# A change to a kernel

A Trainium2 kernel in Tile for eight cores. Each change is traced through the code before it is run; then its result is given, and at the end why.

## The reference

~~~python
import numpy as np
import jax
import jax.numpy as jnp
def _softmax(x, axis=-1):
    return jax.nn.softmax(x, axis=axis)
def _gelu(x):
    return jax.nn.gelu(x, approximate=True)
def _silu(x):
    return jax.nn.silu(x)
def _sigmoid(x):
    return jax.nn.sigmoid(x)
def _layernorm(x, axis=-1, eps=1e-05):
    m = jnp.mean(x, axis=axis, keepdims=True)
    v = jnp.var(x, axis=axis, keepdims=True)
    return (x - m) / jnp.sqrt(v + eps)
def _scatter_add(tgt, idx, src, axis=0):
    return tgt.at[idx].add(src)
def _segment_sum(src, seg, n):
    return jax.ops.segment_sum(src, seg, n)
kernel_name = 'mk_rec_standalone_d1_rec_r8_39ea29'
def setup_float32(seed: int=0):
    np.random.seed(seed)
    _w = jnp.asarray
    def _rec_inputs():
        import jax
        import jax.numpy as jnp
        _rk = jax.random.key(0)
        r_features = jax.random.uniform(jax.random.fold_in(_rk, 1), (512, 2, 5128), jnp.float32, 0.0, 1)
        r_stm = 0.00782532 + 1.00527 * jax.random.normal(jax.random.fold_in(_rk, 2), (512, 2, 1), jnp.float32)
        return (r_features, r_stm)
    r_features, r_stm = _rec_inputs()
    def _L0_rec_setup():
        import jax, jax.numpy as jnp
        import numpy as np
        B, P, NUM_FEATURES, M = (512, 2, 5128, 512)
        key = jax.random.key(0)
        ks = jax.random.split(key, 8)
        return {'features': jax.random.uniform(ks[0], (B, P, NUM_FEATURES), dtype=jnp.float32), 'stm': jax.random.normal(ks[1], (B, P, 1), dtype=jnp.float32), 'W_ft': jax.random.normal(ks[2], (M, NUM_FEATURES), dtype=jnp.float32) * 0.01, 'b_ft': jax.random.normal(ks[3], (M,), dtype=jnp.float32) * 0.01, 'W1': jax.random.normal(ks[4], (32, 2 * M), dtype=jnp.float32) * 0.05, 'b1': jax.random.normal(ks[5], (32,), dtype=jnp.float32) * 0.05, 'W2': jax.random.normal(ks[6], (1, 32), dtype=jnp.float32) * 0.1, 'b2': jax.random.normal(ks[7], (1,), dtype=jnp.float32) * 0.1}
    _L0_rec_all = _L0_rec_setup()
    _L0_rec_in = {k: v for k, v in _L0_rec_all.items() if k in ('W_ft', 'b_ft', 'W1', 'b1', 'W2', 'b2')}
    del _L0_rec_all
    return {'r_features': r_features, 'r_stm': r_stm, 'L0_rec_W_ft': _L0_rec_in['W_ft'], 'L0_rec_b_ft': _L0_rec_in['b_ft'], 'L0_rec_W1': _L0_rec_in['W1'], 'L0_rec_b1': _L0_rec_in['b1'], 'L0_rec_W2': _L0_rec_in['W2'], 'L0_rec_b2': _L0_rec_in['b2']}
def reference_float32(r_features, r_stm, L0_rec_W_ft, L0_rec_b_ft, L0_rec_W1, L0_rec_b1, L0_rec_W2, L0_rec_b2):
    import jax
    import jax.numpy as jnp
    def _L0_rec_ref(features, stm, W_ft, b_ft, W1, b1, W2, b2):
        import jax, jax.numpy as jnp
        import numpy as np
        B, P, NUM_FEATURES, M = (512, 2, 5128, 512)
        w = jnp.einsum('bpf,mf->bpm', features, W_ft) + b_ft
        accumulator = stm * w
        l1_x = jnp.clip(accumulator, 0.0, 1.0).reshape(features.shape[0], -1)
        l2_x = jnp.clip(l1_x @ W1.T + b1, 0.0, 1.0)
        return l2_x @ W2.T + b2
    y = _L0_rec_ref(r_features, r_stm, L0_rec_W_ft, L0_rec_b_ft, L0_rec_W1, L0_rec_b1, L0_rec_W2, L0_rec_b2)
    return y
_drawn_inputs = setup_float32
def setup_float32(seed=0):
    import zlib
    import numpy as np
    out = dict(_drawn_inputs(seed))
    spreads = {}
    factors = {'L0_rec_b_ft': 2.8}
    for name, (base, spread) in spreads.items():
        noise = np.random.default_rng([zlib.crc32(name.encode()), seed]).standard_normal(out[name].shape)
        drawn = base * np.exp(spread * noise) if base else spread * noise
        out[name] = jnp.asarray(drawn.astype(out[name].dtype))
    for name, factor in factors.items():
        out[name] = (out[name] * factor).astype(out[name].dtype)
    return out
def setup_inputs():
    return {k: jnp.asarray(v).astype(jnp.bfloat16) for k, v in setup_float32(0).items()}
def reference(**inputs):
    out = reference_float32(**{k: v.astype(jnp.float32) for k, v in inputs.items()})
    return jax.tree.map(lambda v: v.astype(jnp.bfloat16), out)
~~~

## The kernel

This version passes the check below.

~~~python
from concourse import bass, mybir
from concourse.libnrt import (
    PhysicalAddress,
    get_dma_mask_from_physical,
    logical_to_physical_core_id,
)
from concourse.masks import make_identity
CHIP = 8
NODE = 128
AX = ("core_a", "core_b", "hbm")
KT = 5
FS = 641
PAIRS = [("A", 4), ("B", 6), ("C", 2)]
STEP = {2 * _j + _s: (_n, _q, _s) for _j, (_n, _q) in enumerate(PAIRS) for _s in range(2)}
STEP[6] = ("s", 1, 0)
def input_shard_spec():
    return {
        "L0_rec_W_ft": (None, AX),
        "r_stm": (AX, None, None),
    }
def _mask(src, dst, n):
    free = get_dma_mask_from_physical(src, dst)
    eng = [e for e in range(16) if free >> e & 1][:n]
    return sum(1 << e for e in eng), len(eng)
def kernel(tc, ins, outs):
    nc = tc.nc
    bf = mybir.dt.bfloat16
    f32 = mybir.dt.float32
    A = mybir.AluOpType
    ET = mybir.EngineType
    RELU = mybir.ActivationFunctionType.Relu
    COPY = mybir.ActivationFunctionType.Copy
    X, W = ins["r_features"], ins["L0_rec_W_ft"]
    Xr = X[:, :, :].rearrange("b p f -> (b p) f")
    out = outs[0]
    with (
        tc.sbuf_pool(name="s", bufs=1) as pool,
        tc.psum_pool(name="ring", bufs=4) as ring,
        tc.psum_pool(name="pone", bufs=1) as pone,
    ):
        wn = pool.tile([128, 4, FS], bf, name="wn")
        xn = [pool.tile([128, 640], bf, name=f"xn{s}") for s in range(2)]
        xp = {n: pool.tile([128, 8, 160], bf, name=f"xp{n}") for n in "BC"}
        xb = pool.tile([128, 4, 160], bf, name="xb")
        xo = pool.tile([128, 640], bf, name="xo")
        wt = pool.tile([128, KT, 512], bf, name="wt")
        xtc = pool.tile([128, KT, 256], bf, name="xtc")
        xt = {i: pool.tile([128, KT, 128], bf, name=f"xt{i}") for i in (0, 1, 2, 3, 6, 7)}
        xt |= {4 + s: xtc[:, :, 128 * s : 128 * s + 128] for s in range(2)}
        part = [pool.tile([128, 512], bf, name=f"part{s}") for s in range(6)]
        part += [pool.tile([128, 256], bf, name=f"part6{h}") for h in range(2)]
        recv = {f"{n}{j}": pool.tile([128, 512], bf, name=f"recv{n}{j}") for n, _ in PAIRS for j in range(2)}
        recv |= {f"s{h}": pool.tile([128, 256], bf, name=f"recvs{h}") for h in range(2)}
        slots = list(recv)
        sums = {n: pool.tile([128, 512], bf, name=f"sum{n}") for n in ("A", "B", "AB", "AC", "all")}
        ident = pool.tile([128, 128], bf, name="ident")
        diag = pool.tile([128, 128], bf, name="diag")
        junk = pool.tile([128, 512], bf, name="junk")
        xlt = pool.tile([9, 128], bf, name="xlt")
        stm_b = pool.tile([9, 128], bf, name="stm_b")
        xl9 = pool.tile([128, 128], bf, name="xl9")
        wl9 = pool.tile([128, 512], bf, name="wl9")
        wlr = pool.tile([1, 512], bf, name="wlr")
        stm_c = pool.tile([128, 1], bf, name="stm_c")
        stm_f = pool.tile([128, 1], f32, name="stm_f")
        w1n = pool.tile([128, 8, 32], bf, name="w1n")
        w1t = pool.tile([128, 8, 32], bf, name="w1t")
        b1r = pool.tile([1, 32], bf, name="b1r")
        b2r = pool.tile([1, 1], bf, name="b2r")
        w2c = pool.tile([32, 1], bf, name="w2c")
        ones = pool.tile([1, 64], bf, name="ones")
        warm = pool.tile([1, 64], bf, name="warm")
        l1 = [pool.tile([128, 128], bf, name=f"l1{h}") for h in range(4)]
        l2 = pool.tile([32, 64], bf, name="l2")
        res = pool.tile([1, 64], bf, name="res")
        clip = pool.tile([128, 128], f32, name="clip")
        one_c = pool.tile([128, 1], f32, name="one_c")
        gat = pool.tile([1, 8, 64], bf, name="gat")
        bank = [pone.tile([128, 512], f32, name=f"bank{h}") for h in range(4)]
        red = [t[:, 0:128] for t in bank]
        with (
            tc.manual_schedule(engines={ET.PE, ET.DVE, ET.Activation, ET.SP, ET.Pool}),
            tc.collective(
                replica_groups=[list(range(8))],
                shared_outs=[r[:] for r in recv.values()] + [gat[:], wl9[0:8, :]],
                sems=6,
            ) as cc,
        ):
            nc.vector.memset(xlt[:], 1.0)
            nc.vector.memset(junk[:], 0.0)
            make_identity(nc, ident[:])
            def xor(p, s):
                return (p | s) - (p & s)
            def load_w(mb, eng):
                eng.dma_start(out=wn[:, mb, :], in_=W[128 * mb : 128 * mb + 128, :])
            load_w(0, nc.scalar)
            load_w(1, nc.scalar)
            pid = nc.sync.partition_id()
            f0 = pid * FS
            pair = ((pid + 4) & 6) * 128
            def load_a(s):
                nc.sync.dma_start(out=xn[s][:], in_=Xr[bass.ds(pair + 128 * s, 128), bass.ds(f0, 640)])
            load_a(0)
            load_w(2, nc.sync)
            load_w(3, nc.sync)
            load_a(1)
            def quarters(dst, row, n):
                for i in range(4):
                    nc.sync.dma_start(
                        out=dst[32 * i : 32 * i + 32],
                        in_=Xr[bass.ds(row, n), bass.ds(f0 + 160 * i, 160)].rearrange("(j b) c -> b j c", b=32),
                    )
            for n, q in PAIRS[1:]:
                quarters(xp[n], xor(pid & 6, q) * 128, 256)
            quarters(xb, xor(pid, 1) * 128, 128)
            nc.sync.dma_start(out=xo[:], in_=Xr[bass.ds(pid * 128, 128), bass.ds(f0, 640)])
            stm = ins["r_stm"][:, :, :].rearrange("b p o -> (b p o)")
            nc.gpsimd.dma_start(out=wlr[:], in_=W[:, 640:641].rearrange("m o -> o m"))
            nc.sync.dma_start(out=stm_b[:], in_=stm.unsqueeze(0).to_broadcast([9, 128]))
            nc.sync.dma_start(
                out=xlt[0:8, :], in_=Xr[bass.ds(pid * 128, 128), 640 : 8 * FS : FS].rearrange("n r -> r n")
            )
            w1v = ins["L0_rec_W1"][:, :].rearrange("n (c i a) -> i n c a", i=4, a=32)
            for i in range(4):
                nc.sync.dma_start(out=w1n[32 * i : 32 * i + 32], in_=w1v[i])
            nc.sync.dma_start(out=wl9[9:32, :], in_=junk[9:32, :])
            nc.sync.dma_start(out=wl9[8:9, :], in_=ins["L0_rec_b_ft"][:].unsqueeze(0))
            nc.sync.dma_start(out=b1r[:], in_=ins["L0_rec_b1"][:].unsqueeze(0))
            nc.sync.dma_start(out=b2r[:], in_=ins["L0_rec_b2"][:].unsqueeze(0))
            nc.sync.dma_start(out=w2c[:], in_=ins["L0_rec_W2"][:, :].rearrange("o k -> k o"))
            nc.vector.memset(ones[:], 1.0)
            nc.vector.memset(one_c[:], 1.0)
            nc.vector.memset(gat[:], 0.0)
            nc.vector.memset(wl9[32:64, :], 0.0)
            nc.vector.memset(wl9[64:128, :], 0.0)
            nc.vector.memset(xl9[:], 0.0)
            nc.scalar.copy(warm[:], ones[:])
            idle = ring.tile([128, 512], f32, name="acc")
            for w in (512, 512, 512, 512, 256):
                nc.tensor.matmul(idle[:, 0:w], lhsT=junk[:, 0:128], rhs=junk[:, 0:w], start=True, stop=True)
            def transposes(src, dst, spec):
                v = src[:, 0:640].rearrange("p (c k) -> p k c", k=KT)
                for t, ks, copy in spec:
                    t = t[:].bitcast(bf)[:, 0 : 128 * len(ks)].rearrange("p (k c) -> p k c", c=128)
                    for k in ks:
                        nc.tensor.transpose(t[:, k - ks[0], :], v[:, k], ident[:])
                    copy(dst[:, ks[0] : ks[-1] + 1, :], t)
            def wcols(mb):
                return wt[:, :, 128 * mb : 128 * mb + 128]
            def dve_xpose(dst, src):
                v = src.rearrange("p j (a k) -> p k j a", k=KT)
                for k in range(KT):
                    nc.vector.transpose(dst[:, k, :], v[:, k])
            def acc():
                return ring.tile([128, 512], f32, name="acc")
            def mm(a, i, lo=0, hi=512):
                for k in range(KT):
                    nc.tensor.matmul(a, lhsT=xt[i][:, k, :], rhs=wt[:, k, lo:hi], start=k == 0, stop=k == KT - 1)
            def into_red(src, lo, dg, mb, last=False):
                nc.tensor.matmul(
                    red[mb], lhsT=src[:, lo : lo + 128], rhs=dg, start=False, stop=last, skip_group_check=True
                )
            sem = {n: cc.sems[{"A": 0, "B": 0, "C": 1 + (n == "C1")}.get(n[0], 3 + (n == "s1"))] for n in slots}
            cnt = {}
            def send(steps):
                for arm in tc.SwitchCoreId([ET.Pool], n=2 * NODE):
                    par = arm.node_id_4 & 1
                    rank = arm.logical % CHIP
                    base = arm.logical % NODE - rank
                    src = arm.pa.phys % NODE
                    for i in steps:
                        n, q, s = STEP[min(i, 6)]
                        if n == "s":
                            to, slot = rank ^ 1, f"s{i - 6}"
                        else:
                            to, slot = ((rank & 6) ^ q) + s, f"{n}{rank & 1}"
                        dst = logical_to_physical_core_id(base + to, par, trn_type="TRN2")
                        pa = PhysicalAddress.from_phys(dst)
                        mask, cnt[slot] = _mask(src, dst, 8 if q & 4 else 16)
                        cc.remote_dma(
                            recv[slot][:], part[i][:], remote_sem=sem[slot],
                            pid=pa.pnc, routing_id=pa.rid, dma_engine_mask=mask,
                        )
            def arrived(*names):
                cc.wait_inc(sem[names[0]], sum(cnt[n] for n in names), acquire=[recv[n][:] for n in names])
            def add(dst, x, y):
                nc.vector.tensor_tensor(dst[:], x[:], y[:], op=A.add)
            vcopy, scopy = nc.vector.tensor_copy, nc.scalar.copy
            lo, hi, full = range(0, 2), range(2, 5), range(0, 5)
            transposes(wn[:, 0, :], wcols(0), [(bank[0], full, vcopy)])
            transposes(wn[:, 1, :], wcols(1), [(bank[1], full, scopy)])
            transposes(xn[0], xt[0], [(bank[3], lo, scopy), (bank[2], hi, vcopy)])
            transposes(wn[:, 2, :], wcols(2), [(bank[0], full, vcopy)])
            transposes(wn[:, 3, :], wcols(3), [(bank[1], lo, scopy), (bank[3], hi, vcopy)])
            a = acc()
            mm(a[:, 0:256], 0, 0, 256)
            transposes(xn[1], xt[1], [(bank[2], lo, scopy), (bank[0], hi, vcopy)])
            mm(a[:, 256:512], 0, 256, 512)
            nc.scalar.copy(part[0][:], a[:])
            cc.remote_dma_broadcast_einops(
                wl9[0:8, :], wlr[:], remote_sem=cc.sems[0], repeat="R p f -> S (R p) f"
            )
            nc.gpsimd.dma_start(out=stm_c[:], in_=stm.unsqueeze(1))
            for i in (2, 3):
                dve_xpose(xt[i], xp["B"][:, 4 * i - 8 : 4 * i - 4, :])
            dve_xpose(xtc, xp["C"][:])
            for i in range(1, 4):
                a = acc()
                mm(a[:], i)
                nc.scalar.copy(part[i][:], a[:])
            dve_xpose(xt[6], xb[:])
            for i in range(4, 6):
                a = acc()
                mm(a[:], i)
                nc.scalar.copy(part[i][:], a[:])
                if i == 4:
                    nc.scalar.copy(stm_f[:], stm_c[:])
                    nc.scalar.activation(diag[:], ident[:], COPY, scale=stm_f[:, 0:1])
            v = xo[:].rearrange("p (c k) -> p k c", k=KT)
            for k in range(KT):
                t = bank[k // 4][:, 128 * (k % 4) : 128 * (k % 4) + 128]
                nc.tensor.matmul(t, lhsT=v[:, k], rhs=diag[:], start=True, stop=True)
            scopy(xt[7][:, 0:4, :], bank[0][:].rearrange("p (k c) -> p k c", c=128))
            scopy(xt[7][:, 4, :], bank[1][:, 0:128])
            for h in range(2):
                a = acc()
                mm(a[:, 0:256], 6, 256 * h, 256 * h + 256)
                nc.scalar.copy(part[6 + h][:], a[:, 0:256])
            send(range(8))
            first = ("A0", "A1", "B0", "B1")
            cc.wait_inc(
                sem["A0"], 16 + sum(cnt[n] for n in first), acquire=[recv[n][:] for n in first] + [wl9[0:8, :]]
            )
            for n in ("C0", "C1", "s0", "s1"):
                arrived(n)
            for t in part[4:]:
                nc.gpsimd.memset(t[0:1, 0:1], 0.0)
            add(sums["A"], recv["A0"], recv["A1"])
            add(sums["B"], recv["B0"], recv["B1"])
            add(sums["AB"], sums["A"], sums["B"])
            nc.vector.tensor_tensor(xl9[0:9, :], xlt[:], stm_b[:], op=A.mult)
            add(sums["AC"], sums["AB"], recv["C0"])
            for h in range(2):
                c = slice(256 * h, 256 * h + 256)
                nc.vector.tensor_tensor(sums["all"][:, c], sums["AC"][:, c], recv[f"s{h}"][:], op=A.add)
            nc.vector.transpose(w1t[:].rearrange("p c n -> p (c n)"), w1n[:].rearrange("p c n -> p (c n)"))
            ps2 = acc()[0:32, 0:64]
            ps3 = acc()[0:1, 0:64]
            def own(mb, ks):
                for k in ks:
                    nc.tensor.matmul(
                        red[mb], lhsT=wt[:, k, 128 * mb : 128 * mb + 128], rhs=xt[7][:, k, :],
                        start=k == 0, stop=False, skip_group_check=True,
                    )
            def received(mb):
                into_red(recv["C1"], 128 * mb, diag[:], mb)
                into_red(sums["all"], 128 * mb, diag[:], mb, True)
                if mb == 0:
                    nc.scalar.activation(clip[:], red[mb], RELU, bias=one_c[:], scale=-1.0)
                    nc.scalar.activation(l1[mb][:], clip[:], RELU, bias=one_c[:], scale=-1.0)
                else:
                    nc.vector.tensor_scalar(l1[mb][:], red[mb], 0.0, 1.0, op0=A.max, op1=A.min)
            def layer1(mb):
                for p in range(2):
                    nc.tensor.matmul(
                        ps2, lhsT=w1t[:, 4 * p + mb, :], rhs=l1[mb][:, p::2],
                        start=False, stop=(mb == 3 and p == 1),
                    )
            for mb in range(3):
                own(mb, full)
            for mb in range(3):
                into_red(wl9, 128 * mb, xl9[:], mb)
            own(3, range(0, 3))
            for mb in range(3):
                received(mb)
            own(3, range(3, 5))
            into_red(wl9, 384, xl9[:], 3)
            received(3)
            nc.tensor.matmul(ps2, lhsT=b1r[:], rhs=ones[:], start=True, stop=False)
            nc.tensor.matmul(ps3, lhsT=b2r[:], rhs=ones[:], start=True, stop=False)
            for mb in (1, 2, 0, 3):
                layer1(mb)
            nc.vector.tensor_scalar(l2[:], ps2, 0.0, 1.0, op0=A.max, op1=A.min)
            nc.tensor.matmul(ps3, lhsT=w2c[:], rhs=l2[:], start=False, stop=True)
            nc.vector.tensor_copy(res[:], ps3)
            for arm in tc.SwitchCoreId([ET.Pool], n=2 * NODE):
                par = arm.node_id_4 & 1
                rank = arm.logical % CHIP
                base = arm.logical % NODE - rank
                dst = logical_to_physical_core_id(base, par, trn_type="TRN2")
                pa = PhysicalAddress.from_phys(dst)
                mask, n = _mask(arm.pa.phys % NODE, dst, 16)
                mask &= -mask
                cc.remote_dma(
                    gat[:, rank, :], res[:], remote_sem=cc.sems[5],
                    pid=pa.pnc, routing_id=pa.rid, dma_engine_mask=mask,
                )
            for arm in tc.SwitchCoreId([ET.Pool], n=2 * NODE):
                if arm.logical % CHIP == 0:
                    cc.wait_inc(cc.sems[5], 8, acquire=[gat[:]])
        nc.sync.dma_start(out=out[:, :].rearrange("(x n) o -> x (n o)", x=1), in_=gat[:].rearrange("p r n -> p (r n)"))
~~~

## The check

Each version is built for the chip and then run in the instruction-level simulator with its race detector on. The run must end, and the outputs must be finite and agree with the reference within bounds. A version can fail by a data race, a semaphore race, a deadlock, NaN or inf, wrong values, a read of memory that it has not written, or a refusal by the build. The simulator fills memory that was never written with NaN and refuses most reads of bytes that still belong to an earlier tile. Tile gives a tile its slot at its first write; tiles of one tag take their slots in the order in which the code first writes them, while other ready work may be reordered; a deadlock over slots is found when the kernel is built.

## Change 1, to the kernel above

~~~diff
--- before.py
+++ after.py
@@ -66,16 +66,18 @@
         w1n = pool.tile([128, 8, 32], bf, name="w1n")
         w1t = pool.tile([128, 8, 32], bf, name="w1t")
         b1r = pool.tile([1, 32], bf, name="b1r")
-        b2r = pool.tile([1, 1], bf, name="b2r")
-        w2c = pool.tile([32, 1], bf, name="w2c")
+        b2r = pool.tile([64, 1], bf, name="b2r")
+        b2f = pool.tile([64, 1], f32, name="b2f")
+        w2c = pool.tile([64, 32], bf, name="w2c")
         ones = pool.tile([1, 64], bf, name="ones")
         warm = pool.tile([1, 64], bf, name="warm")
         l1 = [pool.tile([128, 128], bf, name=f"l1{h}") for h in range(4)]
-        l2 = pool.tile([32, 64], bf, name="l2")
-        res = pool.tile([1, 64], bf, name="res")
+        l2 = pool.tile([64, 32], f32, name="l2")
+        l2w = pool.tile([64, 32], f32, name="l2w")
+        res = pool.tile([64, 1], bf, name="res")
         clip = pool.tile([128, 128], f32, name="clip")
         one_c = pool.tile([128, 1], f32, name="one_c")
-        gat = pool.tile([1, 8, 64], bf, name="gat")
+        gat = nc.dram_tensor("gat", [8, 64], bf)
         bank = [pone.tile([128, 512], f32, name=f"bank{h}") for h in range(4)]
         red = [t[:, 0:128] for t in bank]
         with (
@@ -126,11 +128,10 @@
             nc.sync.dma_start(out=wl9[9:32, :], in_=junk[9:32, :])
             nc.sync.dma_start(out=wl9[8:9, :], in_=ins["L0_rec_b_ft"][:].unsqueeze(0))
             nc.sync.dma_start(out=b1r[:], in_=ins["L0_rec_b1"][:].unsqueeze(0))
-            nc.sync.dma_start(out=b2r[:], in_=ins["L0_rec_b2"][:].unsqueeze(0))
-            nc.sync.dma_start(out=w2c[:], in_=ins["L0_rec_W2"][:, :].rearrange("o k -> k o"))
+            nc.sync.dma_start(out=b2r[:], in_=ins["L0_rec_b2"][:].unsqueeze(0).to_broadcast([64, 1]))
+            nc.sync.dma_start(out=w2c[:], in_=ins["L0_rec_W2"][:, :].to_broadcast([64, 32]))
             nc.vector.memset(ones[:], 1.0)
             nc.vector.memset(one_c[:], 1.0)
-            nc.vector.memset(gat[:], 0.0)
             nc.vector.memset(wl9[32:64, :], 0.0)
             nc.vector.memset(wl9[64:128, :], 0.0)
             nc.vector.memset(xl9[:], 0.0)
@@ -240,12 +241,12 @@
             add(sums["AB"], sums["A"], sums["B"])
             nc.vector.tensor_tensor(xl9[0:9, :], xlt[:], stm_b[:], op=A.mult)
             add(sums["AC"], sums["AB"], recv["C0"])
+            nc.vector.tensor_copy(b2f[:], b2r[:])
             for h in range(2):
                 c = slice(256 * h, 256 * h + 256)
                 nc.vector.tensor_tensor(sums["all"][:, c], sums["AC"][:, c], recv[f"s{h}"][:], op=A.add)
             nc.vector.transpose(w1t[:].rearrange("p c n -> p (c n)"), w1n[:].rearrange("p c n -> p (c n)"))
-            ps2 = acc()[0:32, 0:64]
-            ps3 = acc()[0:1, 0:64]
+            ps2 = acc()[0:64, 0:32]
             def own(mb, ks):
                 for k in ks:
                     nc.tensor.matmul(
@@ -263,7 +264,7 @@
             def layer1(mb):
                 for p in range(2):
                     nc.tensor.matmul(
-                        ps2, lhsT=w1t[:, 4 * p + mb, :], rhs=l1[mb][:, p::2],
+                        ps2, lhsT=l1[mb][:, p::2], rhs=w1t[:, 4 * p + mb, :],
                         start=False, stop=(mb == 3 and p == 1),
                     )
             for mb in range(3):
@@ -276,26 +277,27 @@
             own(3, range(3, 5))
             into_red(wl9, 384, xl9[:], 3)
             received(3)
-            nc.tensor.matmul(ps2, lhsT=b1r[:], rhs=ones[:], start=True, stop=False)
-            nc.tensor.matmul(ps3, lhsT=b2r[:], rhs=ones[:], start=True, stop=False)
+            nc.tensor.matmul(ps2, lhsT=ones[:], rhs=b1r[:], start=True, stop=False)
             for mb in (1, 2, 0, 3):
                 layer1(mb)
             nc.vector.tensor_scalar(l2[:], ps2, 0.0, 1.0, op0=A.max, op1=A.min)
-            nc.tensor.matmul(ps3, lhsT=w2c[:], rhs=l2[:], start=False, stop=True)
-            nc.vector.tensor_copy(res[:], ps3)
+            with nc.allow_low_precision("one rounding of a product summed in f32"):
+                nc.vector.tensor_tensor_reduce(
+                    l2w[:], l2[:], w2c[:], scale=1.0, scalar=b2f[:, 0:1], op0=A.mult, op1=A.add, accum_out=res[:]
+                )
             for arm in tc.SwitchCoreId([ET.Pool], n=2 * NODE):
                 par = arm.node_id_4 & 1
                 rank = arm.logical % CHIP
                 base = arm.logical % NODE - rank
                 dst = logical_to_physical_core_id(base, par, trn_type="TRN2")
                 pa = PhysicalAddress.from_phys(dst)
-                mask, n = _mask(arm.pa.phys % NODE, dst, 16)
-                mask &= -mask
+                mask, _ = _mask(arm.pa.phys % NODE, dst, 8)
                 cc.remote_dma(
-                    gat[:, rank, :], res[:], remote_sem=cc.sems[5],
+                    gat[rank : rank + 1, :].rearrange("o n -> n o"), res[:], remote_sem=cc.sems[5],
                     pid=pa.pnc, routing_id=pa.rid, dma_engine_mask=mask,
                 )
             for arm in tc.SwitchCoreId([ET.Pool], n=2 * NODE):
                 if arm.logical % CHIP == 0:
-                    cc.wait_inc(cc.sems[5], 8, acquire=[gat[:]])
-        nc.sync.dma_start(out=out[:, :].rearrange("(x n) o -> x (n o)", x=1), in_=gat[:].rearrange("p r n -> p (r n)"))
+                    cc.wait_inc(cc.sems[5], 64, acquire=[gat[:]])
+        with tc.If(pid == 0, engines=[ET.SP]) if False else tc.If(pid == 0):
+            nc.sync.dma_start(out=out[:, :].rearrange("(x n) o -> x (n o)", x=1), in_=gat[:, :].rearrange("r n -> (r n)").unsqueeze(0))
~~~

### Trace

1. Hunks in order.
   - Tiles: `b2r` becomes [64,1], `b2f` [64,1] f32 is new, and `w2c` becomes [64,32]. `l2` becomes [64,32] f32, `l2w` is new, and `res` becomes [64,1]. `gat` changes from an SBUF tile [1,8,64] to `nc.dram_tensor("gat", [8, 64], bf)`.
   - Loads: `b2r` and `w2c` are broadcast over 64 rows. The memset of `gat` goes.
   - Vector: a copy `b2f` from `b2r` is added.
   - PSUM: `ps2` becomes [64,32], and `ps3` goes from tag `acc`.
   - `layer1`: stationary and moving operands swap.
   - Bias: `ones` and `b1r` swap. Both `ps3` matmuls go, and a `tensor_tensor_reduce` writes `res`.
   - Gather: mask of 8 engines, destination a row of DRAM `gat`, wait on `cc.sems[5]` of 64.
   - Store: placed under `tc.If(pid == 0)`, reading DRAM `gat`.

2. Broadcast loads. `ins["L0_rec_b2"][:].unsqueeze(0)` is [1,1], broadcast to [64,1]. `L0_rec_W2` is [1,32], broadcast to [64,32]. Both destinations have 64 partitions starting at 0, so the counts agree: 64 and 2048 elements. A source may repeat; only a destination must name each element once. Both tiles are written whole before their readers.

3. Layer 1 by shapes. The Trainium skill gives a matmul as `lhsT.T @ rhs`. For `mb=1, p=0`, `l1[1][:, 0::2]` is [128,64] and `w1t[:, 1, :]` is [128,32], so the output is [64,32], which is `ps2`. The last trip is `mb=3, p=1`: `l1[3][:, 1::2]` against `w1t[:, 7, :]`, the same shape. The bias `ones` [1,64] by `b1r` [1,32] also gives [64,32]. Row b, column n holds the sum over both perspectives, since the column of `l1` is 2b+p. The algebra is the transpose of the old one.

4. Do the accumulation bits hold? `ps2` occupies one bank, partitions 0 to 63, which is two whole quadrants. The bias matmul with `start=True` comes before `layer1` in TensorE order and covers the same 64 by 32 elements. The eight following matmuls use `start=False`. No other group shares that bank. The sums come out right.

5. Ring of four slots. The code writes tag `acc` for `idle`, six accumulators for steps 0 to 5, two halves for step 6, then `ps2`. Dropping `ps3` removes one claimant. All earlier accumulators have been read by a ScalarE copy into `part`, and nothing reads `idle`, so `ps2` finds a released slot.

6. The Vector tail. `l2` is written from PSUM with one PSUM tensor input, and its output is f32 in SBUF. The reduce takes `l2` and `w2c`, both [64,32] in SBUF at partition 0, so the quadrant rule about two SBUF inputs does not apply. The scalar `b2f[:, 0:1]` is a [64,1] f32 operand, and `b2f` is copied from `b2r` well ahead on the same engine. Is the bf16 accumulator output accepted? `accum_out=res[:]` is bf16, and `nc.allow_low_precision(...)` encloses the call. That leaves the instruction's keyword signature, whose definition is not printed. Numerically the result is clip(...)·w2 plus b2, as in the reference, with one rounding.

7. Semaphore of the gather. `_mask(src, dst, 8)` takes up to 8 free engines. Eight senders at 8 increments make 64, equal to `cc.wait_inc(cc.sems[5], 64, ...)`. The old code used one engine each and waited on 8, so the scale is consistent. Could a sender have fewer than 8? The count is discarded into `_`, so nothing printed corrects it. The main exchange asks for 8 on the routes with `q & 4` and sums real counts, which does not prove 8 for every route to rank 0, nor for rank 0 to itself. The definition of `get_dma_mask_from_physical`, which gives `_mask` the free engines, is outside the printed lines. If a route had fewer, core 0 would never reach 64. The 64 rows of `res` divide by 8, so every engine would have work.

8. The destination in DRAM. `gat[rank : rank + 1, :].rearrange("o n -> n o")` is [64,1] against `res` [64,1], in two-byte runs. Each sender writes only its own row of 64 elements, so no destination overlaps. The hang page of the Trainium skill mentions a remote DMA into HBM, so the hardware path exists. Is this helper able to do it? Every other `shared_outs` entry is an SBUF pool tile, where one address is valid on every core. `gat` is now an internal DRAM tensor, created directly from `nc` rather than from a DRAM tile pool, and given to `shared_outs=[... gat[:] ...]`, to `remote_dma` with `pid=pa.pnc, routing_id=pa.rid`, and to `acquire`. A DRAM tensor's address on another core is not the local one plus a core offset by any printed line. The builder's handling is left out, so this stays an open risk of refusal.

9. Unwritten reads. The memset of `gat` is gone. On core 0 all eight rows arrive before the wait of 64 ends. On cores 1 to 7 `gat` is never written, and the store that would read it is under `tc.If(pid == 0)`. So no unwritten read follows if the branch works. Those cores leave `out` unwritten; formerly they stored zeros, which could not match the reference, so the comparison must rest on core 0. Whether the finite test looks at the others is not printed.

10. The conditional itself. The line `tc.If(pid == 0, engines=[ET.SP]) if False else tc.If(pid == 0)` always evaluates the second form. `pid` comes from `nc.sync.partition_id()`, so it is a value on the SP engine. The If here names no engines, and the unused arm is the one restricting it to SP. If the default involves all engines, the other four have no register for `pid`, and the build would object. The dead arm shows that the choice of engines mattered, yet no printed line defines the default. The block stands outside `manual_schedule`, with only an SP instruction inside.

11. Order of store after wait. The Pool wait acquires `gat[:]` in the arm of rank 0; the SP store reads `gat` after the collective closes. With an SBUF tile, Tile tracked that pair. For a DRAM tensor the order depends on the access being tracked by tensor, or on the end of the collective region. Nothing printed denies it, and the acquire names the very bytes read, so a race is less likely than a refusal.

12. Weighing. The arithmetic, shapes, PSUM groups and total of 64 all close. The exposed places are the DRAM `gat` as a remote target and shared output, the engine-less `tc.If` on an SP-only value, and to a lesser degree the discarded engine count and the store's order. The first two would be met in the build, before any simulation, and so rank first. If the builder accepts both, the riskiest access is the SP read of DRAM `gat`, closed by `cc.wait_inc(cc.sems[5], 64, acquire=[gat[:]])`. The forecast leans slightly towards a refusal by the build, with a pass a strong alternative.

Verdict before the run: the build refuses it (chance of passing: 42 in 100).

### Result

The version passed the check.

## Why change 1 passed

A near version produced NaN or inf:

~~~text
concourse.bass_interp.WorkerFailure: Worker process crashed during simulation: 2 (exit code 1), 3 (exit code 1), 4 (exit code 1), 5 (exit code 1), 6 (exit code 1), 7 (exit code 1), 8 (exit code 1)
Worker 2 raised bass_rust.NonfiniteError: gat has 512 nan elements, 100%
(The other workers' errors are in this exception's `raised`, and on stderr.)
~~~

From that version to this one:

~~~diff
--- before.py
+++ after.py
@@ -292,5 +292,5 @@
                 dst = logical_to_physical_core_id(base, par, trn_type="TRN2")
                 pa = PhysicalAddress.from_phys(dst)
-                mask, n = _mask(arm.pa.phys % NODE, dst, 16)
+                mask, _ = _mask(arm.pa.phys % NODE, dst, 8)
                 cc.remote_dma(
                     gat[rank : rank + 1, :].rearrange("o n -> n o"), res[:], remote_sem=cc.sems[5],
@@ -299,4 +299,5 @@
             for arm in tc.SwitchCoreId([ET.Pool], n=2 * NODE):
                 if arm.logical % CHIP == 0:
-                    cc.wait_inc(cc.sems[5], 8 * n, acquire=[gat[:]])
-        nc.sync.dma_start(out=out[:, :].rearrange("(x n) o -> x (n o)", x=1), in_=gat[:, :].rearrange("r n -> (r n)").unsqueeze(0))
+                    cc.wait_inc(cc.sems[5], 64, acquire=[gat[:]])
+        with tc.If(pid == 0, engines=[ET.SP]) if False else tc.If(pid == 0):
+            nc.sync.dma_start(out=out[:, :].rearrange("(x n) o -> x (n o)", x=1), in_=gat[:, :].rearrange("r n -> (r n)").unsqueeze(0))
~~~

The place most easily broken is the read of `gat` on the seven cores that gather nothing. Every core sends `res` to `gat[rank : rank + 1, :]` on the one core `logical_to_physical_core_id(base, par, trn_type="TRN2")`, so rows land on rank 0 alone. The change also removed `nc.vector.memset(gat[:], 0.0)` and made `gat` a DRAM tensor, so elsewhere all 8 × 64 = 512 elements stay as the simulator's NaN.

The near version stored `gat` on every core. Its message, `gat has 512 nan elements, 100%`, names workers 2 to 8: seven of eight, the number of cores that receive nothing. The message does not name the reading instruction, but the unguarded `nc.sync.dma_start(out=out...)` is the only read of `gat` in the code. Here that store sits under `tc.If(pid == 0)`, so only the filled copy is read. The dead `if False` arm changes nothing.

On rank 0 the order comes from `cc.wait_inc(cc.sems[5], 64, acquire=[gat[:]])`. By a settled fact it executes nothing on Pool; the later read of `gat` waits for the count, and after the join for the largest over the arms. The run ended, and every announced count is waited for, so the 64 increments (8 senders × 8) arrived.

The deciding rule, that unwritten memory holds NaN, is the check's own and is shown by the message.

The trace in hindsight. Steps 10 and 12 went wrong. Step 10 says that "If the default involves all engines, the other four have no register for `pid`, and the build would object"; step 12 turned that conditional into the leading forecast, beside the doubt of step 8 about DRAM `gat` as a remote target. No printed rule refuses either, and step 8 itself cited the Trainium skill's hang page on remote DMA into HBM. The pass shows that the build accepts both; it does not show what the default engines are, so step 10's conditional itself stays untested. Step 10's "The dead arm shows that the choice of engines mattered" has no support, since that arm is never evaluated.

Step 9 had already found and closed the real risk: no writer of `gat` on cores 1 to 7, and a store only for `pid == 0`. Step 12 then named the wait as the closing line, though the guard closes the unwritten read; the wait only orders rank 0's.

Step 11 speaks of "the Pool wait" and leans on the end of the collective; the declared count binds the store itself through `acquire=[gat[:]]`. Step 7's fear of fewer than 64 increments is not borne out in the passing run.

To carry over. When a gather buffer loses its initial memset and only one core receives the rows, list for every core who writes it before the final read, and check that the read is guarded to the receiving core.
